# A change to a kernel

A Trainium2 kernel in raw Bass. Each change is traced through the code before it is run; then its result is given, and at the end why.

## The inputs

The reference program's inputs, by name, type and shape:

~~~text
x: float32 [3125, 256]
src: int32 [50000]
dst: int32 [50000]
edge_weight: float32 [50000]
L1_gnn_W_gc: float32 [256, 256]
L1_gnn_b_gc: float32 [256]
L1_gnn_W_res: float32 [256, 256]
L1_gnn_b_res: float32 [256]
L1_gnn_Wg: float32 [256, 64]
L1_gnn_bg: float32 [64]
L1_gnn_w1: float32 [64, 256, 512]
L1_gnn_b1: float32 [64, 512]
L1_gnn_w2: float32 [64, 512, 256]
L1_gnn_b2: float32 [64, 256]
L1_gnn_gamma: float32 [256]
L1_gnn_beta: float32 [256]
L2_gnn_betas: float32 [4]
L3_gnn_W1: float32 [256, 256]
L3_gnn_a_src1: float32 [4, 64]
L3_gnn_a_dst1: float32 [4, 64]
L3_gnn_b1: float32 [256]
L3_gnn_W2: float32 [256, 256]
L3_gnn_a_src2: float32 [4, 64]
L3_gnn_a_dst2: float32 [4, 64]
L3_gnn_b2: float32 [256]
L3_gnn_W3: float32 [256, 256]
L3_gnn_a_src3: float32 [4, 64]
L3_gnn_a_dst3: float32 [4, 64]
L3_gnn_b3: float32 [256]
~~~

## The kernel

This version passes the check below. Parts that the changes do not touch are left out, as marked.

~~~python
from contextlib import ExitStack
import concourse.bass as bass
from concourse import mybir
ALU = mybir.AluOpType
ACT = mybir.ActivationFunctionType
AX = mybir.AxisListType
F32 = mybir.dt.float32
BF16 = mybir.dt.bfloat16
I32 = mybir.dt.int32
U32 = mybir.dt.uint32
ds = bass.ds
P = 128
N = 3125
NB = -(-N // P)
NP = NB * P
LAST = N - (NB - 1) * P
D = 256
DH = D // 2
E = 50000
J = -(-E // P)
J += -J % 4
TAIL = E - (P - 1) * J
G = 4
GE = G * P
U = 6
NG = (E + NB * (GE - 1)) // GE
T = NG * G
SPARE = T * P
# ... lines 29 to 32 left out
LN_EPS = 1e-5
# ... lines 34 to 45 left out
EXPERTS = 64
# ... lines 47 to 53 left out
def tagged(nc, name):
    return f"{name}_{nc.next_id()}"
class Shared:
    pass
class Semaphores:
    def __init__(self, nc):
        self.nc, self.held = nc, []
# ... lines 61 to 69 left out
class Chain:
    def __init__(self, eng, sem, base=0):
        self.eng, self.sem, self.base, self.n = eng, sem, base, 0
    def mark(self, ins):
        self.n += 1
        ins.then_inc(self.sem, 1)
        return ins
    def done(self, ins):
        self.mark(ins)
        self.eng.wait_ge(self.sem, self.base + self.n)
# ... lines 80 to 109 left out
class Numbers:
    def __init__(self, nc, eng, table, name, top=NB - 1, ring=U):
        self.eng, self.table, self.top, self.ring = eng, table, top, ring
        self.regs = [eng.alloc_register(tagged(nc, f"{name}{n}_")) for n in range(2 * ring)]
    def load(self, i):
        self.eng.load(self.regs, self.table[:, ds(i * self.ring, 2 * self.ring)])
# ... lines 116 to 120 left out
def rows(dram):
    return dram.rearrange("(b p) c -> p b c", p=P)
def b3(ap, n):
    return ap.unsqueeze(2).to_broadcast([ap.shape[0], ap.shape[1], n])
def mid(ap, n):
    return ap.unsqueeze(1).to_broadcast([ap.shape[0], n, ap.shape[1]])
def load_inputs(nc, k, a):
    with Semaphores(nc) as sem, ExitStack() as ctx:
        s_clear = sem("s_clear")
        s_iota = sem("s_iota")
# ... lines 131 to 145 stand in the diff
                nc.vector.memset(padrec[:, :, 3:4], SPARE).then_inc(s_pad, 1)
                nc.vector.memset(k.ones[:, :], 1.0)
                nc.vector.memset(k.zero[:, :], 0.0)
                dve.wait_ge(s_iota, 2)
                nc.vector.tensor_scalar(k.ident[:, :], k.iota[:, :], pcol[:, 0:1], None, ALU.is_equal).then_inc(s_const, 1)
                nc.vector.tensor_scalar(k.identb[:, :], k.iota[:, :], pcol[:, 0:1], None, ALU.is_equal).then_inc(s_const, 1)
                nc.vector.tensor_scalar(k.tri[:, :], k.iota[:, :], pcol[:, 0:1], None, ALU.is_gt).then_inc(s_const, 1)
            @block.gpsimd
            def _(pool):
                nc.gpsimd.iota(k.iota[:, :], [[1, P]], base=0, channel_multiplier=0,
                               allow_small_or_imprecise_dtypes=True).then_inc(s_iota, 1)
                nc.gpsimd.iota(pcol[:, :], [[0, 1]], base=0, channel_multiplier=1,
# ... lines 158 to 175 stand in the diff
        sb = lambda n, s, d: ctx.enter_context(nc.sbuf_tensor(tagged(nc, n), s, d))
        s_chain = sem("s_chain")
        s_cnt = sem("s_cnt")
        s_tot = sem("s_tot")
        s_gb = sem("s_gb")
        s_gbd = sem("s_gbd")
        blk_i = sb("blk_i", [P, 2, J], I32)
        blk = sb("blk", [P, 2, J], F32)
        loc_i = sb("loc_i", [P, 2, J], I32)
        loc = sb("loc", [P, 2, J], F32)
        mask = sb("mask", [P, NK, 2, J], BF16)
        cnt = sb("cnt", [P, NK, 2], F32)
        bnum = sb("bnum", [P, NK], F32)
        scan = sb("scan", [P, 2, J], F32)
        pos = sb("pos", [P, 2, J], F32)
        onesj = sb("onesj", [P, J], F32)
        gi = sb("gi", [P, 2, NK], I32)
        gf = sb("gf", [P, 2, NK], F32)
        gend = sb("gend", [P, 2, NK], F32)
        offs = sb("offs", [P, 2, NK], F32)
        gb_f = sb("gb_f", [P, 2], F32)
        gb_i = sb("gb_i", [P, 2], I32)
# ... lines 198 to 204 stand in the diff
        with nc.Block() as block:
            @block.gpsimd
            def _(pool):
                nc.gpsimd.iota(bnum[:, :], [[1, NK]], base=0, channel_multiplier=0,
                               allow_small_or_imprecise_dtypes=True).then_inc(s_cnt, 1)
            @block.vector
            def _(dve):
                c = Chain(dve, s_chain)
# ... lines 213 to 221 left out
                with dve.Fori(0, NK) as b:
# ... lines 223 to 226 left out
                nc.vector.tensor_reduce(cnt[:, :, :], mask[:, :, :, :], AX.X, ALU.add).then_inc(s_cnt, 1)
# ... lines 228 to 262 left out
                c.done(nc.vector.tensor_scalar(pos[:, :, :], pos_i[:, :, :], float(T), None, ALU.mult))
                c.done(nc.vector.tensor_tensor(pos[:, :, :], pos[:, :, :], tile_i[:, :, :], ALU.add))
                c.done(nc.vector.scalar_tensor_tensor(out=pos[:, :, :], in0=mask[:, NB, :, :], scalar=float(SPARE),
                                                      in1=pos[:, :, :], op0=ALU.mult, op1=ALU.add))
                for n, col in ((0, 4), (1, 3)):
                    c.mark(nc.vector.tensor_scalar(R[:, :, col], pos[:, n, :], float(SPARE), None, ALU.min))
                c.mark(nc.vector.tensor_scalar(R[:, :, 0], k.keys[:, 1, :], float(NP - 1), None, ALU.min))
                c.mark(nc.vector.tensor_copy(R[:, :, 2].bitcast(F32), k.wts[:, :]))
                c.mark(nc.vector.tensor_copy(R[:, :, 1].bitcast(F32), loc[:, 0, :]))
                dve.wait_ge(s_chain, c.n)
            @block.tensor
            def _(pe):
                pe.wait_ge(s_cnt, NK + 2)
                c2 = cnt[:, :, :].rearrange("p b k -> p (b k)")
                nc.tensor.matmul(pref[:, :], k.tri[:, :], c2, start=True, stop=True)
                nc.tensor.matmul(tot[:, :], k.ones[:, 0:P], c2, start=True, stop=True).then_inc(s_tot, 1)
            @block.sync
            def _(sp):
                sp.wait_ge(s_gb, 1)
                for n in range(2):
                    sp.dma_start(k.gb_d[n, :, :], gb_i[:, n:n + 1]).then_inc(s_gbd, 16)
                sp.wait_ge(s_gbd, 32)
# ... lines 285 to 306 stand in the diff
                zeros = k.acc[:, :, :].rearrange("p b c -> p (b c)")
                fwd = k.fwd_d.rearrange("(p t) c -> p (t c)", p=P)
                chunk = T * W_FWD // FILLS
                for n in range(FILLS):
                    sp.dma_start(fwd[:, n * chunk:(n + 1) * chunk], zeros[:, 0:chunk]).then_inc(s_zeroed, 16)
                for t in range(0, MT, NB):
# ... lines 313 to 368 stand in the diff
        q = k.sems
        nth = lambda t: turn * NG + t
        use = lambda i, j: turn * uses(j) + i
        rec = sb("rec", [P, U, G, 4], I32)
        hs = sb("hs", [P, U, G, width], F32)
# ... lines 374 to 376 left out
        with nc.Block() as block:
            @block.sync
            def _(sp):
                def step(i, j):
                    t = i * U + j
                    if not (isinstance(i, int) and i == 0):
                        sp.wait_ge(q.gather[j], use(i, j) * (16 * G))
                        sp.sem_inc(q.gate_sp, 1)
                        sp.wait_ge(q.oh, nth(t - U + 1))
                        sp.sem_inc(q.gate_sp, 1)
                    sp.dma_start(rec[:, j, :, :], k.rec_d[:, ds(t * G, G), :]).then_inc(q.rec[j], 16)
                pipeline(sp, step, 0)
            @block.gpsimd
            def _(pool):
                def step(i, j):
# ... lines 392 to 395 left out
                    pool.sem_inc(q.gate_pool, 1)
                    for g in range(G):
                        nc.gpsimd.indirect_dma_start(
                            out=hs[:, j, g, :], out_offset=None, in_=table,
                            in_offset=bass.IndirectOffsetOnAxis(ap=rec[:, j, g, 0:1], axis=0)).then_inc(q.gather[j], 16)
                pipeline(pool, step, 0)
            @block.vector
            def _(dve):
# ... lines 404 to 406 left out
                def step(i, j):
                    if now := lagged(i, j, 0):
# ... lines 409 to 412 left out
                        nc.vector.tensor_tensor(oh[:, j % 2, :, :], mid(k.iota[:, :], G),
                                                b3(recf[:, j, :, 1], P), ALU.is_equal).then_inc(q.oh, 1)
# ... lines 415 to 435 left out
def send_messages(nc, k):
    with Semaphores(nc) as sem, ExitStack() as ctx:
        sb = lambda n, s, d=F32: ctx.enter_context(nc.sbuf_tensor(tagged(nc, n), s, d))
# ... lines 439 to 447 left out
        s_sent = [sem(f"s_sent{j}") for j in range(U)]
# ... lines 449 to 457 left out
        with nc.Block() as block:
            @block.sync
            def _(sp):
                def step(i, j):
                    t = i * U + j
                    if not (isinstance(i, int) and i == 0):
                        sp.wait_ge(s_sent[j], i * (16 * G))
                        sp.sem_inc(s_gate_sp, 1)
                    sp.dma_start(rec[:, j, :, :], k.rec_d[:, ds(t * G, G), :]).then_inc(s_rec[j], 16)
                pipeline(sp, step, 0)
            @block.gpsimd
            def _(pool):
                def step(i, j):
                    t = i * U + j
                    pool.wait_ge(s_msg, t + 1)
                    pool.sem_inc(s_gate_pool, 1)
                    for g in range(G):
                        nc.gpsimd.indirect_dma_start(
                            out=k.fwd_d, out_offset=bass.IndirectOffsetOnAxis(ap=rec[:, j, g, 3:4], axis=0),
                            in_=msg[:, j, g, :], in_offset=None, bounds_check=SPARE - 1,
                                oob_is_err=False).then_inc(s_sent[j], 16)
                pipeline(pool, step, 0)
                for j in range(U):
                    pool.wait_ge(s_sent[j], uses(j) * (16 * G))
            @block.vector
            def _(dve):
# ... lines 484 to 486 left out
                def step(i, j):
                    if now := lagged(i, j, 0):
# ... lines 489 to 492 left out
                        V.tensor_tensor(oh[:, j, :, :], mid(k.iota[:, :], G), b3(recf[:, j, :, 1], P), ALU.is_equal).then_inc(s_oh, 1)
                    if last := lagged(i, j, 1):
                        i1, j1, t = last
                        V.tensor_scalar(loc[:, j1 % 2, :], rec[:, j1, :, 0], P - 1, None, ALU.bitwise_and).then_inc(s_loc, 1)
                        if not (isinstance(t, int) and t < U):
                            dve.wait_ge(s_sent[j1], i1 * (16 * G))
# ... lines 499 to 501 left out
                        V.tensor_tensor(msg[:, j1, :, 0:DH], psM[:, j1 % 2, :].rearrange("p (g c) -> p g c", g=G),
                                        b3(recf[:, j1, :, 2], DH), ALU.mult).then_inc(s_msg, 1)
                pipeline(dve, step, 1)
            @block.scalar
            def _(act):
                def step(i, j):
                    t = i * U + j
                    act.wait_ge(s_turned, t + 1)
                    if not (isinstance(i, int) and i == 0):
                        act.wait_ge(s_got, t - U + 1)
                    nc.scalar.activation(ohT[:, j, :, :].rearrange("p g e -> p (g e)"), psT[:, j % 2, :], ACT.Copy).then_inc(s_ohT, 1)
                pipeline(act, step, 0)
# ... lines 514 to 536 left out
def receive_messages(nc, k, accF):
    with Semaphores(nc) as sem, ExitStack() as ctx:
        sb = lambda n, s, d=F32: ctx.enter_context(nc.sbuf_tensor(tagged(nc, n), s, d))
        cols = DH + 1
        q = k.sems
# ... lines 542 to 552 left out
        s_clear = sem("s_clear")
# ... lines 554 to 557 left out
        with nc.Block() as block:
            @block.sync
            def _(sp):
                def step(i, j):
                    t = i * U + j
                    if not (isinstance(i, int) and i == 0):
                        sp.wait_ge(q.gather[j], i * (16 * G))
                        sp.sem_inc(q.gate_sp, 1)
                        sp.wait_ge(s_msg, t - U + 1)
                        sp.sem_inc(q.gate_sp, 1)
                    sp.dma_start(rec[:, j, :, :], k.rec_d[:, ds(t * G, G), :]).then_inc(q.rec[j], 16)
                    if not (isinstance(i, int) and i == 0):
                        sp.wait_ge(s_vF, t - U + 1)
                        sp.sem_inc(q.gate_sp, 1)
                    sp.dma_start(fw[:, j, :, :], fwd[:, ds(t * G, G), :]).then_inc(s_fw[j], 16)
                pipeline(sp, step, 0)
            @block.gpsimd
            def _(pool):
                def step(i, j):
# ... lines 577 to 580 left out
                    pool.sem_inc(q.gate_pool, 1)
                    for g in range(G):
                        nc.gpsimd.indirect_dma_start(
                            out=hs[:, j, g, :], out_offset=None, in_=k.tab_bwd,
                            in_offset=bass.IndirectOffsetOnAxis(ap=rec[:, j, g, 0:1], axis=0)).then_inc(q.gather[j], 16)
                pipeline(pool, step, 0)
            @block.vector
            def _(dve):
                V = nc.vector
                V.memset(k.acc[:, :, :], 0.0).then_inc(s_clear, 1)
                V.memset(accF[:, :, :], 0.0).then_inc(s_clear, 1)
                V.memset(msg[:, :, :, :], 1.0).then_inc(s_clear, 1)
                dve.wait_ge(s_clear, 3)
                blocks = Numbers(nc, dve, k.gb[:, 0, :], "block")
                blocksF = Numbers(nc, dve, k.gb[:, 1, :], "blockF")
                def step(i, j):
                    if now := lagged(i, j, 0):
# ... lines 598 to 609 left out
                        V.tensor_tensor(msg[:, j % 2, :, 0:DH], hs[:, j, :, :], b3(recf[:, j, :, 2], DH), ALU.mult).then_inc(s_msg, 1)
# ... lines 611 to 644 left out
def weighted_means(nc, k, a):
    send_messages(nc, k)
    with ExitStack() as ctx:
        sem = lambda n: ctx.enter_context(nc.semaphore(tagged(nc, n)))
# ... lines 649 to 652 left out
        with nc.Block() as block:
            @block.vector
            def _(dve):
                c = Chain(dve, s_deg)
                parts = ((0, k.acc, DH), (1, accF, 0))
                for key, v, _ in parts:
                    c.mark(nc.vector.tensor_scalar(k.deg[:, key, :], v[:, :, DH], 1.0, None, ALU.max))
                dve.wait_ge(s_deg, c.n)
                c.done(nc.vector.reciprocal(rdeg[:, :, :], k.deg[:, :, :]))
                for key, v, _ in parts:
                    c.mark(nc.vector.tensor_tensor(v[:, :, 0:DH], v[:, :, 0:DH], b3(rdeg[:, key, :], DH), ALU.mult))
                dve.wait_ge(s_deg, c.n)
                for key, v, lo in parts:
                    c.mark(nc.vector.tensor_tensor(k.X[:, :, lo:lo + DH], k.X[:, :, lo:lo + DH], v[:, :, 0:DH], ALU.add))
def block_steps(eng, step, lag):
    step(0)
    with eng.Fori(1, NB) as b:
# ... lines 670 to 672 left out
def paired_blocks(eng, step, lag):
    for b in range(3):
        step(b, b % 2)
    with eng.Fori(1, (NB - 1) // 2) as i:
        step(i * 2 + 1, 1)
        step(i * 2 + 2, 0)
    for b in range(NB, NB + lag):
        step(b, b % 2)
def block_before(b, lag):
    if isinstance(b, int) and not 0 <= b - lag < NB:
# ... lines 683 to 689 stand in the diff
        s_sd = sem("s_sd")
        s_rs = sem("s_rs")
        s_st = sem("s_st")
        root = sb("root", [P, 2, NB], F32)
        rs = sb("rs", [P, 2, NB], F32)
        with nc.Block() as block:
            @block.scalar
            def _(act):
                nc.scalar.activation(root[:, :, :], k.deg[:, :, :], ACT.Sqrt).then_inc(s_sd, 1)
            @block.vector
            def _(dve):
                dve.wait_ge(s_sd, 1)
                nc.vector.reciprocal(rs[:, :, :], root[:, :, :]).then_inc(s_rs, 1)
                dve.wait_ge(s_rs, 1)
                nc.vector.tensor_tensor(k.acc[:, :, 0:D], k.H[:, :, 0:D], b3(rs[:, 1, :], D), ALU.mult).then_inc(s_rs, 1)
            @block.sync
            def _(sp):
                sp.wait_ge(s_rs, 2)
                sp.dma_start(rows(k.tab_gc), k.acc[:, :, 0:D]).then_inc(s_st, 16)
                sp.wait_ge(s_st, 16)
# ... lines 710 to 737 left out
        with nc.Block() as block:
            @block.sync
            def _(sp):
                for n, w in enumerate((a["L1_gnn_W_gc"], a["L1_gnn_W_res"])):
                    sp.dma_start(W[:, n, :, :], w.rearrange("(c p) n -> p c n", p=P)).then_inc(s_w, 16)
                sp.dma_start(Wg[:, :, :], a["L1_gnn_Wg"].rearrange("(c p) n -> p c n", p=P)).then_inc(s_w, 16)
                for n, v in enumerate((a["L1_gnn_b_gc"], a["L1_gnn_b_res"])):
                    sp.dma_start(bias2[:, n, :], v.unsqueeze(0)).then_inc(s_w, 16)
                sp.dma_start(bg[:, :], a["L1_gnn_bg"].unsqueeze(0)).then_inc(s_w, 16)
            @block.vector
            def _(dve):
                dve.wait_ge(s_w, 6 * 16)
                nc.vector.tensor_tensor(bias[:, :], bias2[:, 0, :], bias2[:, 1, :], ALU.add).then_inc(s_bias, 1)
                def step(b):
                    if not (isinstance(b, int) and b == NB):
                        if not (isinstance(b, int) and b == 0):
                            dve.wait_ge(s_t1, b)
                        nc.vector.tensor_scalar(mh[:, 0, :], pick(k.acc, b, slice(0, D)).rearrange("p a c -> p (a c)"),
                                                rs[:, 0, ds(b, 1)], None, ALU.mult).then_inc(s_ms, 1)
# ... lines 757 to 767 left out
            def _(act):
                def step(b):
                    if not (isinstance(b, int) and b == NB):
                        if not (isinstance(b, int) and b == 0):
                            act.wait_ge(s_t1, b)
                            act.sem_inc(s_gate, 1)
# ... lines 774 to 784 left out
                    if not (isinstance(b, int) and b == NB):
                        act.wait_ge(s_y, b + 1)
                        act.sem_inc(s_gate, 1)
                        nc.scalar.activation(pick(k.Y, b, slice(None)).rearrange("p a c -> p (a c)"), xs[:, :],
                                             ACT.Copy).then_inc(s_yc, 1)
                s_gate = sem("s_gate")
# ... lines 791 to 827 left out
def route(nc, k, a):
    with ExitStack() as ctx:
        sb = lambda n, s, d=F32: ctx.enter_context(nc.sbuf_tensor(tagged(nc, n), s, d))
        sem = lambda n: ctx.enter_context(nc.semaphore(tagged(nc, n)))
# ... lines 832 to 865 left out
        with nc.Block() as block:
            @block.gpsimd
            def _(pool):
                nc.gpsimd.iota(enum[:, :], [[1, EXPERTS]], base=0, channel_multiplier=0,
                               allow_small_or_imprecise_dtypes=True).then_inc(s_iota, 1)
                nc.gpsimd.iota(node[:, :], [[P, NB]], base=0, channel_multiplier=1,
                               allow_small_or_imprecise_dtypes=True).then_inc(s_iota, 1)
                nc.gpsimd.iota(beyond[:, :, :], [[0, 2], [0, NB]], base=MT * P, channel_multiplier=1,
                               allow_small_or_imprecise_dtypes=True).then_inc(s_iota, 1)
            @block.vector
            def _(dve):
# ... lines 877 to 898 left out
                V.tensor_tensor(ex[:, 0, :], top[:, 1, :], top[:, 0, :], ALU.subtract).then_inc(s_exp, 1)
# ... lines 900 to 942 left out
            def _(act):
                act.wait_ge(s_exp, 1)
                nc.scalar.activation(ex[:, 1, :], ex[:, 0, :], ACT.Exp).then_inc(s_exp, 1)
            @block.tensor
            def _(pe):
                pe.wait_ge(s_exp, 1)
                for n in range(NC):
                    r = flat(cnt)[:, n * CH:(n + 1) * CH]
                    nc.tensor.matmul(pre[:, n, 0:CH], k.tri[:, :], r, start=True, stop=True)
                    mm = nc.tensor.matmul(tot[:, n, 0:CH], k.ones[:, 0:P], r, start=True, stop=True)
                mm.then_inc(s_pre, 1)
            @block.sync
            def _(sp):
                sp.wait_ge(s_et, 1)
                sp.dma_start(k.et_d, et_i[:, :]).then_inc(s_etd, 16)
                sp.wait_ge(s_etd, 16)
                sp.dma_start(k.et[:, UE:UE + P], k.et_d.rearrange("p a -> (p a)").unsqueeze(0)).then_inc(s_etd, 16)
                sp.wait_ge(s_etd, 32)
    RING = 5
    with ExitStack() as ctx:
        sb = lambda n, s, d=F32: ctx.enter_context(nc.sbuf_tensor(tagged(nc, n), s, d))
        sem = lambda n: ctx.enter_context(nc.semaphore(tagged(nc, n)))
        s_row = [sem(f"s_row{n}") for n in range(RING)]
        s_put = [sem(f"s_put{n}") for n in range(RING)]
        s_gate = sem("s_gate")
        row = sb("row", [P, RING, D])
        to = sb("to", [P, RING, 2], I32)
        with nc.Block() as block:
            @block.vector
            def _(dve):
                with dve.Fori(0, NB // RING) as i:
                    for n in range(RING):
                        b = i * RING + n
                        dve.wait_ge(s_put[n], i * 32)
                        nc.vector.tensor_copy(row[:, n:n + 1, :], pick(k.Y, b, slice(None))).then_inc(s_row[n], 1)
                        nc.vector.tensor_copy(to[:, n:n + 1, :], pick(k.slot_put, b, slice(None))).then_inc(s_row[n], 1)
            @block.gpsimd
            def _(pool):
                with pool.Fori(0, NB // RING) as i:
                    for n in range(RING):
                        pool.wait_ge(s_row[n], i * 2 + 2)
                        pool.sem_inc(s_gate, 1)
                        for m in range(TOP_K):
                            nc.gpsimd.indirect_dma_start(
                                out=k.xbuf, out_offset=bass.IndirectOffsetOnAxis(ap=to[:, n, m:m + 1], axis=0),
                                in_=row[:, n, :], in_offset=None, bounds_check=MT * P - 1,
                                oob_is_err=False).then_inc(s_put[n], 16)
                for n in range(RING):
                    pool.wait_ge(s_put[n], NB // RING * 32)
def experts(nc, k, a):
    with ExitStack() as ctx:
        sb = lambda n, s, d=F32: ctx.enter_context(nc.sbuf_tensor(tagged(nc, n), s, d))
        sem = lambda n: ctx.enter_context(nc.semaphore(tagged(nc, n)))
# ... lines 996 to 1009 left out
        s_gate = sem("s_gate")
# ... lines 1011 to 1027 left out
        with nc.Block() as block:
            @block.sync
            def _(sp):
                sp.dma_start(b1[:, :], a["L1_gnn_b1"]).then_inc(s_b1, 16)
                tiles = Numbers(nc, sp, k.et[:, :], "expert", EXPERTS - 1, UE)
                def step(i, n):
                    t = i * UE + n
                    e = tiles.at(n, 0)
                    if late(t, UE):
                        sp.wait_ge(s_h, t - UE + 1)
                        sp.sem_inc(s_gate, 1)
                    sp.dma_start(x[:, n, :], k.xbuf_t[ds(t, 1), :, :].rearrange("a p c -> (a p) c")).then_inc(s_x[n], 16)
                    sp.dma_start(w1[:, n, :, :], a["L1_gnn_w1"][ds(e, 1), :, :].rearrange("a (c p) h -> p (a c) h", p=P)).then_inc(s_w[n], 16)
                    if late(t, UE):
                        sp.wait_ge(s_y, t - UE + 1)
                        sp.sem_inc(s_gate, 1)
                    sp.dma_start(w2[:, n, :, :], a["L1_gnn_w2"][ds(e, 1), :, :].rearrange("a (c p) h -> p (a c) h", p=P)).then_inc(s_w[n], 16)
                    if late(t, UE):
                        sp.wait_ge(s_ys, t - UE + 1)
                        sp.sem_inc(s_gate, 1)
                    sp.dma_start(b2[:, n, :], a["L1_gnn_b2"][ds(e, 1), :].rearrange("a c -> (a c)").partition_broadcast(P)).then_inc(s_w[n], 16)
                pipeline(sp, step, 0, MT, tiles, UE)
            @block.gpsimd
            def _(pool):
                def step(i, n):
                    t = i * UE + n
                    pool.wait_ge(s_ys, t + 1)
                    pool.sem_inc(s_gate2, 1)
                    pool.dma_start(k.ybuf_t[ds(t, 1), :, :].rearrange("a p c -> (a p) c"), y[:, n, :]).then_inc(s_out[n], 16)
                pipeline(pool, step, 0, MT, ring=UE)
                for n in range(UE):
                    pool.wait_ge(s_out[n], MT // UE * 16)
# ... lines 1060 to 1134 left out
def combine(nc, k, a):
    RING = 5
    with ExitStack() as ctx:
        sb = lambda n, s, d=F32: ctx.enter_context(nc.sbuf_tensor(tagged(nc, n), s, d))
        sem = lambda n: ctx.enter_context(nc.semaphore(tagged(nc, n)))
# ... lines 1140 to 1142 left out
        s_gate = sem("s_gate")
# ... lines 1144 to 1151 left out
        mean = sb("mean", [P, D])
        var = sb("var", [P, D])
# ... lines 1154 to 1156 left out
        with nc.Block() as block:
            @block.sync
            def _(sp):
                for n, v in enumerate((a["L1_gnn_gamma"], a["L1_gnn_beta"])):
                    sp.dma_start(aff[:, n, :], v.partition_broadcast(P)).then_inc(s_gb, 16)
            @block.gpsimd
            def _(pool):
                with pool.Fori(0, NB // RING) as i:
                    for n in range(RING):
                        pool.wait_ge(s_from[n], i + 1)
                        pool.sem_inc(s_gate, 1)
                        for m in range(TOP_K):
                            nc.gpsimd.indirect_dma_start(
                                out=row[:, n, m, :], out_offset=None, in_=k.ybuf,
                                in_offset=bass.IndirectOffsetOnAxis(ap=frm[:, n, m:m + 1], axis=0)).then_inc(s_get[n], 16)
            @block.vector
            def _(dve):
# ... lines 1174 to 1188 left out
                c.done(V.tensor_scalar(mean[:, :], ps[:, 0, 0:D], 1.0 / N, None, ALU.mult))
                c.done(V.tensor_tensor(Yf, Yf, mid(mean[:, :], NB), ALU.subtract))
                dve.wait_ge(s_sum, 2)
                c.done(V.tensor_scalar(var[:, :], ps[:, 1, 0:D], 1.0 / N, BN_EPS, ALU.mult, ALU.add))
                dve.wait_ge(s_sd, 1)
                c.done(V.reciprocal(var[:, :], std[:, :]))
                dve.wait_ge(s_gb, 32)
                c.done(V.tensor_tensor(var[:, :], var[:, :], aff[:, 0, :], ALU.mult))
                c.done(V.tensor_tensor(Yf, Yf, mid(var[:, :], NB), ALU.mult))
                c.done(V.tensor_tensor(Yf, Yf, mid(aff[:, 1, :], NB), ALU.add))
                c.done(V.tensor_tensor(k.X[:, :, :], k.X[:, :, :], Yf, ALU.add))
            @block.scalar
            def _(act):
                act.wait_ge(s_bn, 2)
                nc.scalar.activation(k.acc[:, :, 0:D], Yf, ACT.Square).then_inc(s_sq, 1)
                act.wait_ge(s_bn, 3)
                nc.scalar.activation(std[:, :], var[:, :], ACT.Sqrt).then_inc(s_sd, 1)
            @block.tensor
            def _(pe):
                for n, (src, wait) in enumerate(((k.Y, (s_add, 2 * NB)), (k.acc, (s_sq, 1)))):
                    pe.wait_ge(*wait)
                    nc.tensor.matmul(ps[:, n, 0:D], k.ones[0:LAST, 0:P], src[0:LAST, NB - 1, 0:D], start=True, stop=False)
                    for b in range(NB - 1):
# ... lines 1212 to 1218 stand in the diff
        q = k.sems
        HN = sb("HN", [P, NB, D])
        betas = sb("betas", [P, L2_LAYERS])
        peak = sb("peak", [P, NB])
        ss = sb("ss", [P, NB])
# ... lines 1224 to 1234 left out
        rec = sb("rec", [P, U, G, 4], I32)
# ... lines 1236 to 1260 left out
            def _(sp):
                sp.dma_start(betas[:, :], a["L2_gnn_betas"].partition_broadcast(P)).then_inc(s_beta, 16)
                sp.wait_ge(s_beta, 16)
            @block.vector
            def _(dve):
                nc.vector.memset(k.H[:, :, D + 1:W_AGNN], 1.0)
        with nc.Fori(0, L2_LAYERS) as layer:
            with nc.Block() as block:
                @block.scalar
                def _(act):
                    nc.scalar.activation(HN[:, :, :], k.H[:, :, 0:D], ACT.Square).then_inc(s_sq, 1)
                    act.wait_ge(s_node, layer * 5 + 2)
                    nc.scalar.activation(rn[:, :], ss[:, :], ACT.Sqrt).then_inc(s_sq, 1)
# ... lines 1274 to 1286 left out
                def _(sp):
                    sp.wait_ge(s_node, layer * 5 + 3)
                    sp.dma_start(rows(k.tab_agnn), k.H[:, :, 0:W_AGNN]).then_inc(s_tab, 16)
                    sp.wait_ge(s_tab, layer * 16 + 16)
                    sp.sem_inc(q.gate_sp, 1)
            with nc.Block() as block:
# ... lines 1293 to 1296 left out
                def _(sp):
                    def step(i, j):
                        t = i * U + j
                        if not (isinstance(i, int) and i == 0):
                            sp.wait_ge(q.gather[j], use(i, j) * (16 * G))
                            sp.sem_inc(q.gate_sp, 1)
                            sp.wait_ge(q.oh, nth(t - U + 1))
                            sp.sem_inc(q.gate_sp, 1)
                        sp.dma_start(rec[:, j, :, :], k.rec_d[:, ds(t * G, G), :]).then_inc(q.rec[j], 16)
                    pipeline(sp, step, 0)
                @block.gpsimd
                def _(pool):
                    def step(i, j):
# ... lines 1310 to 1313 left out
                        pool.sem_inc(q.gate_pool, 1)
                        for g in range(G):
                            nc.gpsimd.indirect_dma_start(
                                out=hs[:, j, g, :], out_offset=None, in_=k.tab_agnn,
                                in_offset=bass.IndirectOffsetOnAxis(ap=rec[:, j, g, 0:1], axis=0)).then_inc(q.gather[j], 16)
                    pipeline(pool, step, 0)
                @block.vector
                def _(dve):
                    V = nc.vector
                    blocks = Numbers(nc, dve, k.gb[:, 0, :], "block")
                    def step(i, j):
# ... lines 1325 to 1335 left out
                        if old:
# ... lines 1337 to 1339 left out
                            V.tensor_tensor(tt[:, h3, :], lg[:, h3, :], psQ[:, 0:G], ALU.subtract).then_inc(q.tt, 1)
# ... lines 1341 to 1359 left out
                        if mid_:
                            dve.wait_ge(q.b, flow(t2) + 1)
                            dve.wait_ge(q.ev, flow(t2) + 1)
                            dve.sem_inc(q.gate_dve, 1)
# ... lines 1364 to 1377 left out
                        if mid_:
                            dve.wait_ge(q.m, flow(t2) + 1)
                            V.tensor_tensor(df[:, h2:h2 + 1], at, mn[:, h2:h2 + 1], ALU.subtract).then_inc(q.df, 1)
                        weighted(2, 3)
                        if mid_:
                            dve.wait_ge(q.df, flow(t2) + 1)
                            dve.sem_inc(q.gate_dve, 1)
# ... lines 1385 to 1460 left out
            with nc.Block() as block:
                @block.vector
                def _(dve):
                    c = Chain(dve, s_end, layer * 4)
                    V = nc.vector
                    c.done(V.tensor_scalar(ss[:, :], k.acc[:, :, D + 1], 1e-16, None, ALU.add))
                    c.done(V.reciprocal(rn[:, :], ss[:, :]))
                    c.done(V.tensor_tensor(HN[:, :, :], k.acc[:, :, 0:D], b3(rn[:, :], D), ALU.mult))
                    c.mark(V.tensor_scalar(k.H[:, :, 0:D], HN[:, :, :], 0.0, None, ALU.max))
        s_x = sem("s_x")
        with nc.Block() as block:
            @block.vector
            def _(dve):
# ... lines 1474 to 1480 stand in the diff
        q = k.sems
        W = sb("W", [P, L3_LAYERS, 2, W_GAT + HEADS])
        att = sb("att", [P, 2, L3_LAYERS, D])
        prod = sb("prod", [P, 2, 2, D])
# ... lines 1485 to 1487 left out
        sp_ = sb("sp", [P, NB, 2, HEADS])
        smax = sb("smax", [P, NB, HEADS])
        part = sb("part", [P, NB, HEADS])
        heads = sb("heads", [P, 1], I32)
# ... lines 1492 to 1548 left out
            def _(pool):
                nc.gpsimd.iota(node[:, :], [[P, NB]], base=0, channel_multiplier=1,
                               allow_small_or_imprecise_dtypes=True).then_inc(s_first, 1)
# ... lines 1552 to 1565 left out
        with nc.Fori(0, L3_LAYERS) as layer:
            with ExitStack() as node:
# ... lines 1568 to 1571 left out
                with nc.Block() as block:
# ... lines 1573 to 1575 left out
                    def _(dve):
                        V = nc.vector
                        V.tensor_copy(bnow[:, :], bcol[:, ds(layer, 1), :].rearrange("p a c -> p (a c)")).then_inc(s_bn, 1)
                        def step(b, slot):
                            if now := block_before(b, 0):
# ... lines 1581 to 1583 left out
                                V.tensor_tensor(xs[:, slot, :].rearrange("p (h c) -> p h c", h=HEADS),
                                                row(k.acc, b0, W_GAT).rearrange("p (h c) -> p h c", h=HEADS)[:, :, 0:C_HEAD],
                                                b3(row(den, b0, HEADS), C_HEAD), ALU.mult).then_inc(s_xs, 1)
                            if old := block_before(b, 2):
# ... lines 1588 to 1590 left out
                                V.tensor_copy(pick(sp_, b2, 0, slice(None)).rearrange("p a c -> p (a c)"),
                                              psH[:, slot, W_GAT:W_GAT + HEADS]).then_inc(s_h, 1)
# ... lines 1593 to 1611 left out
                    def _(pool):
                        pool.wait_ge(s_xs, nth(NB))
                        pool.sem_inc(q.gate_pool, 1)
                        nc.gpsimd.memset(k.acc[:, LB:, :], 0.0)
# ... lines 1616 to 1648 left out
                    def _(sp):
                        sp.wait_ge(s_node, layer * 11 + 5)
                        sp.dma_start(rows(k.tab_gat), k.H[:, :, :]).then_inc(s_tab, 16)
                        sp.wait_ge(s_tab, layer * 16 + 16)
                        sp.sem_inc(q.gate_sp, 1)
            with ExitStack() as grp:
# ... lines 1655 to 1681 left out
                with nc.Block() as block:
# ... lines 1683 to 1690 left out
                    def _(sp):
                        def step(i, j):
                            t = i * U + j
                            if not (isinstance(i, int) and i == 0):
                                sp.wait_ge(q.gather[j], use(i, j) * (16 * G))
                                sp.sem_inc(q.gate_sp, 1)
                                sp.wait_ge(q.oh, nth(t - U + 1))
                                sp.sem_inc(q.gate_sp, 1)
                            sp.dma_start(rec[:, j, :, :], k.rec_d[:, ds(t * G, G), :]).then_inc(q.rec[j], 16)
                        pipeline(sp, step, 0)
                    @block.gpsimd
                    def _(pool):
                        def step(i, j):
# ... lines 1704 to 1707 left out
                            pool.sem_inc(q.gate_pool, 1)
                            for g in range(G):
                                nc.gpsimd.indirect_dma_start(
                                    out=hs[:, j, g, :], out_offset=None, in_=k.tab_gat,
                                    in_offset=bass.IndirectOffsetOnAxis(ap=rec[:, j, g, 0:1], axis=0)).then_inc(q.gather[j], 16)
                        pipeline(pool, step, 0)
                    @block.vector
                    def _(dve):
                        V = nc.vector
                        blocks = Numbers(nc, dve, k.gb[:, 0, :], "block")
                        def step(i, j):
# ... lines 1719 to 1755 left out
                            if old:
                                dve.wait_ge(s_lg, own(t) * 2 + 2)
                                V.tensor_tensor(g3(t3), g3(t2_), q3[:, :, 1, :], ALU.subtract).then_inc(q.tt, 1)
# ... lines 1759 to 1780 left out
                            if mid_:
# ... lines 1782 to 1784 left out
                                V.tensor_tensor(df[:, h2, :], at(peak), top[:, h2, :], ALU.subtract).then_inc(q.df, 1)
# ... lines 1786 to 1788 left out
                                dve.sem_inc(q.gate_dve, 1)
# ... lines 1790 to 1802 left out
                    def _(act):
                        def step(i, j):
# ... lines 1805 to 1825 left out
                            if now:
# ... lines 1827 to 1836 left out
                                nc.scalar.activation(oh[:, j, :, :].rearrange("p g e -> p (g e)"), away[:, :, :].rearrange("p g e -> p (g e)"),
                                                     ACT.Relu, bias=1.0, scale=-1.0).then_inc(q.oh, 1)
# ... lines 1839 to 1893 left out
                def _(dve):
                    c = Chain(dve, s_end, layer * 2)
                    c.done(nc.vector.tensor_scalar(smax[:, :, :], A4[:, :, :, C_HEAD], 1e-30, None, ALU.max))
                    c.mark(nc.vector.reciprocal(den[:, :, :], smax[:, :, :]))
# ... lines 1898 to 1900 left out
        with nc.Block() as block:
            @block.scalar
            def _(act):
                act.wait_ge(s_norm, 2)
                nc.scalar.activation(k.acc[:, :, 0:D], F, ACT.Square).then_inc(s_sq, 1)
                act.wait_ge(s_norm, 3)
                nc.scalar.activation(rt[:, :], nrm[:, :], ACT.Sqrt).then_inc(s_sq, 1)
# ... lines 1908 to 1923 left out
def build(nc, a, stop=99):
    with ExitStack() as ctx:
        sb = lambda n, s, d: ctx.enter_context(nc.sbuf_tensor(tagged(nc, n), s, d))
        k = Shared()
        k.X = sb("X", [P, NB, D], F32)
        k.H = sb("H", [P, NB, W_ROW], F32)
# ... lines 1930 to 1939 left out
        k.rec_d = nc.dram_tensor("rec_d", (P, T, 4), I32).ap()
        k.rec_rows = k.rec_d.rearrange("p t c -> (p t) c")
        k.fwd_d = nc.dram_tensor("fwd_d", (SPARE, W_FWD), F32).ap()
        k.gb_d = nc.dram_tensor("gb_d", (2, P, 1), I32).ap()
        k.tab_bwd = nc.dram_tensor("tab_bwd", (NP, DH), F32).ap()
# ... lines 1945 to 1951 left out
        k.et_d = nc.dram_tensor("et_d", (P, 1), I32).ap()
        sem = lambda n: ctx.enter_context(nc.semaphore(n))
        q = k.sems = Shared()
# ... lines 1955 to 1969 left out
        q.e = sem("s_e")
        q.msg3 = sem("s_msg3")
        q.ln = sem("s_ln")
        q.ln_sq = sem("s_ln_sq")
# ... lines 1974 to 1979 stand in the diff
        k.norms = 0
# ... lines 1981 to 1992 stand in the diff
                msb = lambda n, s, d: moe.enter_context(nc.sbuf_tensor(n, s, d))
                k.Y = msb("Y", [P, NB, D], F32)
                k.gate = msb("gate", [P, TOP_K, NB], F32)
                k.slot_put = msb("slot_put", [P, NB, TOP_K], I32)
                k.slot_get = msb("slot_get", [P, NB, TOP_K], I32)
                k.et = msb("et", [1, P + 2 * UE], I32)
                with nc.sbuf_tensor("logits", [P, NB, EXPERTS], F32) as logits:
# ... lines 2000 to 2009 left out
def store(nc, k, a):
    with ExitStack() as ctx:
        s_out = ctx.enter_context(nc.semaphore(tagged(nc, "s_out")))
        with nc.Block() as block:
            @block.sync
            def _(sp):
                sp.dma_start(rows(a["out"][0:(NB - 1) * P, :]), k.X[:, 0:NB - 1, :]).then_inc(s_out, 16)
                sp.dma_start(a["out"][(NB - 1) * P:N, :], k.X[0:LAST, NB - 1, :]).then_inc(s_out, 16)
                sp.wait_ge(s_out, 32)
# ... lines 2019 to 2035 left out
~~~

## The check

Each version is built for the chip and then run in the instruction-level simulator with its race detector on. The run must end, and the outputs must be finite and agree with the reference within bounds. A version can fail by a data race, a semaphore race, a deadlock, NaN or inf, wrong values, a read of memory that it has not written, or a refusal by the build. The simulator fills memory that was never written with NaN and refuses most reads of bytes that still belong to an earlier tile.

## Change 1, to the kernel above

~~~diff
--- before.py
+++ after.py
@@ -131,15 +131,15 @@
         s_const = sem("s_const")
         s_in = sem("s_in")
         s_pad = sem("s_pad")
-        s_padout = sem("s_padout")
-        padrec = ctx.enter_context(nc.sbuf_tensor(tagged(nc, "padrec"), [P, T, 4], I32))
+        q = k.sems
+        padrec = k.padrec
         pcol = k.pcol
         with nc.Block() as block:
             @block.vector
             def _(dve):
-                nc.vector.memset(k.X[:, NB - 1, :], 0.0).then_inc(s_clear, 1)
                 nc.vector.memset(k.keys[:, :, :], NP).then_inc(s_clear, 1)
                 nc.vector.memset(k.wts[:, :], 0.0).then_inc(s_clear, 1)
+                nc.vector.memset(k.X[:, NB - 1, :], 0.0).then_inc(s_clear, 1)
                 nc.vector.memset(padrec[:, :, :], 0).then_inc(s_pad, 1)
                 dve.wait_ge(s_pad, 1)
                 nc.vector.memset(padrec[:, :, 1:2].bitcast(F32), NOWHERE).then_inc(s_pad, 1)
@@ -158,18 +158,17 @@
                                allow_small_or_imprecise_dtypes=True).then_inc(s_iota, 1)
             @block.sync
             def _(sp):
-                sp.dma_start(k.X[:, 0:NB - 1, :], rows(a["x"][0:(NB - 1) * P, :])).then_inc(s_in, 16)
                 sp.wait_ge(s_clear, 3)
-                sp.dma_start(k.X[0:LAST, NB - 1, :], a["x"][(NB - 1) * P:N, :]).then_inc(s_in, 16)
                 for n, key in enumerate((a["dst"], a["src"])):
                     sp.dma_start(k.keys[0:P - 1, n, :], key[0:(P - 1) * J].rearrange("(p j) -> p j", j=J)).then_inc(s_in, 16)
                     sp.dma_start(k.keys[P - 1:P, n, 0:TAIL], key[(P - 1) * J:E].unsqueeze(0)).then_inc(s_in, 16)
                 sp.dma_start(k.wts[0:P - 1, :], a["edge_weight"][0:(P - 1) * J].rearrange("(p j) -> p j", j=J)).then_inc(s_in, 16)
                 sp.dma_start(k.wts[P - 1:P, 0:TAIL], a["edge_weight"][(P - 1) * J:E].unsqueeze(0)).then_inc(s_in, 16)
+                sp.dma_start(k.X[:, 0:NB - 1, :], rows(a["x"][0:(NB - 1) * P, :])).then_inc(q.x, 16)
+                sp.dma_start(k.X[0:LAST, NB - 1, :], a["x"][(NB - 1) * P:N, :]).then_inc(q.x, 16)
                 sp.wait_ge(s_pad, 3)
-                sp.dma_start(k.rec_d, padrec[:, :, :]).then_inc(s_padout, 16)
-                sp.wait_ge(s_in, 8 * 16)
-                sp.wait_ge(s_padout, 16)
+                sp.dma_start(k.rec_d, padrec[:, :, :]).then_inc(q.padout, 16)
+                sp.wait_ge(s_in, 6 * 16)
 def sort_edges(nc, k):
     NK = NB + 1
     with Semaphores(nc) as sem, ExitStack() as ctx:
@@ -198,7 +197,6 @@
         pos_i = sb("pos_i", [P, 2, J], I32)
         tile_i = sb("tile_i", [P, 2, J], I32)
         R = sb("R", [P, J, 5], I32)
-        slot = sb("slot", [P, 2, G, 5], I32)
         pref = ctx.enter_context(nc.psum_tensor(tagged(nc, "pref"), [P, NK * 2], F32))
         tot = ctx.enter_context(nc.psum_tensor(tagged(nc, "tot"), [P, NK * 2], F32))
         le = sb("le", [P, 2, NB], F32)
@@ -285,22 +283,21 @@
                 for n in range(2):
                     sp.dma_start(k.gb[:, n, U:U + P], k.gb_d[n, :, :].rearrange("g k -> k g")).then_inc(s_gbd, 16)
                 sp.wait_ge(s_gbd, 64)
-        s_slot = [sem(f"s_slot{n}") for n in range(2)]
+        AHEAD = 8
+        BATCHES = J // AHEAD
         s_sent = [sem(f"s_sent{n}") for n in range(2)]
-        s_gate = sem("s_gate")
-        Rf = R[:, :, :].rearrange("p j c -> p (j c)")
-        STEPS = J // (2 * G)
+        norm = Norm(nc, k, sb)
         s_zero = sem("s_zero")
         s_zeroed = sem("s_zeroed")
         with nc.Block() as block:
             @block.vector
             def _(dve):
                 nc.vector.memset(k.acc[:, :, :], 0.0).then_inc(s_zero, 1)
-                with dve.Fori(0, STEPS) as i:
-                    for n in range(2):
-                        dve.wait_ge(s_sent[n], i * (16 * G))
-                        nc.vector.tensor_copy(slot[:, n, :, :].rearrange("p g c -> p (g c)"),
-                                              Rf[:, ds((i * 2 + n) * (G * 5), G * 5)]).then_inc(s_slot[n], 1)
+                dve.wait_ge(k.sems.x, 32)
+                norm.on_vector(dve)
+            @block.scalar
+            def _(act):
+                norm.on_scalar(act)
             @block.sync
             def _(sp):
                 sp.wait_ge(s_zero, 1)
@@ -313,56 +310,63 @@
                     n = min(NB, MT - t)
                     sp.dma_start(rows(k.xbuf[t * P:(t + n) * P, :]), k.acc[:, 0:n, 0:D]).then_inc(s_zeroed, 16)
                 sp.wait_ge(s_zeroed, (-(-MT // NB) + FILLS) * 16)
+                sp.wait_ge(k.sems.ln_h, norm.n * 2 + 2)
+                sp.dma_start(rows(k.tab_bwd), k.H[:, :, DH:D]).then_inc(k.sems.ln_st, 16)
+                sp.wait_ge(k.sems.ln_st, 16)
             @block.gpsimd
             def _(pool):
-                with pool.Fori(0, STEPS) as i:
-                    for n in range(2):
-                        pool.wait_ge(s_slot[n], i + 1)
-                        pool.sem_inc(s_gate, 1)
-                        for g in range(G):
-                            nc.gpsimd.indirect_dma_start(
-                                out=k.rec_rows, out_offset=bass.IndirectOffsetOnAxis(ap=slot[:, n, g, 4:5], axis=0),
-                                in_=slot[:, n, g, 0:4], in_offset=None, bounds_check=SPARE - 1,
-                                oob_is_err=False).then_inc(s_sent[n], 16)
+                pool.wait_ge(k.sems.padout, 16)
+                for n in range(BATCHES):
+                    if n > 1:
+                        pool.wait_ge(s_sent[n % 2], n // 2 * (16 * AHEAD))
+                    for j in range(n * AHEAD, (n + 1) * AHEAD):
+                        nc.gpsimd.indirect_dma_start(
+                            out=k.rec_rows, out_offset=bass.IndirectOffsetOnAxis(ap=R[:, j, 4:5], axis=0),
+                            in_=R[:, j, 0:4], in_offset=None, bounds_check=SPARE - 1, oob_is_err=False).then_inc(s_sent[n % 2], 16)
                 for n in range(2):
-                    pool.wait_ge(s_sent[n], STEPS * 16 * G)
-def layernorm(nc, k, write):
+                    pool.wait_ge(s_sent[n], (BATCHES + 1 - n) // 2 * (16 * AHEAD))
+class Norm:
+    def __init__(self, nc, k, sb):
+        self.nc, self.k = nc, k
+        self.n = k.norms
+        k.norms += 1
+        self.sq = sb("sq", [P, NB, D], F32)
+        self.mean = sb("mean", [P, NB], F32)
+        self.var = sb("var", [P, NB], F32)
+        self.rstd = sb("rstd", [P, NB], F32)
+    def on_vector(self, dve):
+        nc, k, q, n = self.nc, self.k, self.k.sems, self.n
+        sq, mean, var, rstd = self.sq, self.mean, self.var, self.rstd
+        c = Chain(dve, q.ln, n * 6)
+        Hf = k.H[:, :, 0:D]
+        c.done(nc.vector.tensor_reduce(mean[:, :], k.X[:, :, :], AX.X, ALU.add))
+        c.done(nc.vector.tensor_scalar(mean[:, :], mean[:, :], 1.0 / D, None, ALU.mult))
+        c.done(nc.vector.tensor_tensor(Hf, k.X[:, :, :], b3(mean[:, :], D), ALU.subtract))
+        dve.wait_ge(q.ln_sq, n + 1)
+        c.done(nc.vector.tensor_reduce(var[:, :], sq[:, :, :], AX.X, ALU.add))
+        c.done(nc.vector.tensor_scalar(var[:, :], var[:, :], 1.0 / D, LN_EPS, ALU.mult, ALU.add))
+        dve.wait_ge(q.ln_sd, n + 1)
+        c.done(nc.vector.reciprocal(rstd[:, :], mean[:, :]))
+        nc.vector.tensor_tensor(sq[:, :, :], Hf, b3(rstd[:, :], D), ALU.mult).then_inc(q.ln_h, 1)
+    def on_scalar(self, act):
+        nc, k, q, n = self.nc, self.k, self.k.sems, self.n
+        sq, mean, var = self.sq, self.mean, self.var
+        act.wait_ge(q.ln, n * 6 + 3)
+        nc.scalar.activation(sq[:, :, :], k.H[:, :, 0:D], ACT.Square).then_inc(q.ln_sq, 1)
+        act.wait_ge(q.ln, n * 6 + 5)
+        nc.scalar.activation(mean[:, :], var[:, :], ACT.Sqrt).then_inc(q.ln_sd, 1)
+        act.wait_ge(q.ln_h, n * 2 + 1)
+        nc.scalar.activation(k.H[:, :, 0:D], sq[:, :, :], ACT.Relu).then_inc(q.ln_h, 1)
+def layernorm(nc, k):
     with ExitStack() as ctx:
-        sb = lambda n, s, d: ctx.enter_context(nc.sbuf_tensor(tagged(nc, n), s, d))
-        q = k.sems
-        n = k.norms
-        k.norms += 1
-        sq = sb("sq", [P, NB, D], F32)
-        mean = sb("mean", [P, NB], F32)
-        var = sb("var", [P, NB], F32)
-        rstd = sb("rstd", [P, NB], F32)
+        norm = Norm(nc, k, lambda n, s, d: ctx.enter_context(nc.sbuf_tensor(tagged(nc, n), s, d)))
         with nc.Block() as block:
             @block.vector
             def _(dve):
-                c = Chain(dve, q.ln, n * 6)
-                Hf = k.H[:, :, 0:D]
-                c.done(nc.vector.tensor_reduce(mean[:, :], k.X[:, :, :], AX.X, ALU.add))
-                c.done(nc.vector.tensor_scalar(mean[:, :], mean[:, :], 1.0 / D, None, ALU.mult))
-                c.done(nc.vector.tensor_tensor(Hf, k.X[:, :, :], b3(mean[:, :], D), ALU.subtract))
-                dve.wait_ge(q.ln_sq, n + 1)
-                c.done(nc.vector.tensor_reduce(var[:, :], sq[:, :, :], AX.X, ALU.add))
-                c.done(nc.vector.tensor_scalar(var[:, :], var[:, :], 1.0 / D, LN_EPS, ALU.mult, ALU.add))
-                dve.wait_ge(q.ln_sd, n + 1)
-                c.done(nc.vector.reciprocal(rstd[:, :], mean[:, :]))
-                nc.vector.tensor_tensor(sq[:, :, :], Hf, b3(rstd[:, :], D), ALU.mult).then_inc(q.ln_h, 1)
+                norm.on_vector(dve)
             @block.scalar
             def _(act):
-                act.wait_ge(q.ln, n * 6 + 3)
-                nc.scalar.activation(sq[:, :, :], k.H[:, :, 0:D], ACT.Square).then_inc(q.ln_sq, 1)
-                act.wait_ge(q.ln, n * 6 + 5)
-                nc.scalar.activation(mean[:, :], var[:, :], ACT.Sqrt).then_inc(q.ln_sd, 1)
-                act.wait_ge(q.ln_h, n * 2 + 1)
-                nc.scalar.activation(k.H[:, :, 0:D], sq[:, :, :], ACT.Relu).then_inc(q.ln_h, 1)
-            @block.sync
-            def _(sp):
-                if write:
-                    sp.wait_ge(q.ln_h, n * 2 + 2)
-                    sp.wait_ge(q.ln_st, 16 * write(sp, q.ln_st))
+                norm.on_scalar(act)
 def sum_messages(nc, k, turn, table, width):
     with ExitStack() as ctx:
         sb = lambda n, s, d: ctx.enter_context(nc.sbuf_tensor(tagged(nc, n), s, d))
@@ -683,7 +687,7 @@
         return None
     return (b - lag,)
 def graph_conv(nc, k, a):
-    layernorm(nc, k, None)
+    layernorm(nc, k)
     with ExitStack() as ctx:
         sb = lambda n, s, d: ctx.enter_context(nc.sbuf_tensor(tagged(nc, n), s, d))
         sem = lambda n: ctx.enter_context(nc.semaphore(tagged(nc, n)))
@@ -1212,7 +1216,7 @@
                         mm = nc.tensor.matmul(ps[:, n, 0:D], k.ones[:, 0:P], src[:, b, 0:D], start=False, stop=(b == NB - 2))
                     mm.then_inc(s_sum, 1)
 def attention_by_angle(nc, k, a):
-    layernorm(nc, k, None)
+    layernorm(nc, k)
     with ExitStack() as ctx:
         sb = lambda n, s, d=F32: ctx.enter_context(nc.sbuf_tensor(tagged(nc, n), s, d))
         sem = lambda n: ctx.enter_context(nc.semaphore(tagged(nc, n)))
@@ -1474,7 +1478,7 @@
                 nc.vector.tensor_tensor(k.X[:, :, :], k.X[:, :, :], k.H[:, :, 0:D], ALU.add).then_inc(s_x, 1)
                 dve.wait_ge(s_x, 1)
 def graph_attention(nc, k, a):
-    layernorm(nc, k, None)
+    layernorm(nc, k)
     with ExitStack() as ctx:
         sb = lambda n, s, d=F32: ctx.enter_context(nc.sbuf_tensor(tagged(nc, n), s, d))
         sem = lambda n: ctx.enter_context(nc.semaphore(tagged(nc, n)))
@@ -1974,6 +1978,8 @@
         q.ln_sd = sem("s_ln_sd")
         q.ln_h = sem("s_ln_h")
         q.ln_st = sem("s_ln_st")
+        q.x = sem("s_x_in")
+        q.padout = sem("s_padout")
         q.gate_sp = sem("s_gate_sp")
         q.gate_pool = sem("s_gate_pool")
         q.gate_dve = sem("s_gate_dve")
@@ -1981,12 +1987,9 @@
         with ExitStack() as early:
             k.keys = early.enter_context(nc.sbuf_tensor(tagged(nc, "keys"), [P, 2, J], I32))
             k.wts = early.enter_context(nc.sbuf_tensor(tagged(nc, "wts"), [P, J], F32))
+            k.padrec = early.enter_context(nc.sbuf_tensor(tagged(nc, "padrec"), [P, T, 4], I32))
             load_inputs(nc, k, a)
             sort_edges(nc, k)
-        def write_halves(sp, s):
-            sp.dma_start(rows(k.tab_bwd), k.H[:, :, DH:D]).then_inc(s, 16)
-            return 1
-        layernorm(nc, k, write_halves)
         weighted_means(nc, k, a)
         if stop > 1:
             with ExitStack() as moe:
~~~

### Trace

**Step 1. The hunks in order.**
- load_inputs, first hunk: `s_padout` goes. `padrec` becomes `k.padrec`. The memset of `k.X[:, NB - 1, :]` moves to third place.
- load_inputs, sync: the X loads move behind the key and weight loads and count on `q.x`. The pad write counts on `q.padout`. The `s_in` wait drops from 8 to 6 transfers, and the pad wait leaves this block.
- sort_edges: `slot`, `s_slot`, `s_gate`, `Rf` and `STEPS` go. `AHEAD`, `BATCHES` and `norm` come in.
- Second block of sort_edges: Vector runs the norm, a Scalar stream is added, sync stores `tab_bwd`, and Pool scatters straight from `R`.
- `Norm` takes the body of `layernorm`; three callers lose their argument.
- build: `q.x`, `q.padout` and `k.padrec` are added, and the separate first norm goes.

**Step 2. Clearing and loading.** Three Vector memsets each add 1 to `s_clear`, and sync has `sp.wait_ge(s_clear, 3)` ahead of every load now. Only at 3 are keys, weights and the last block of X all cleared, so the new memset order is harmless. The loads on `s_in` are two for each of two keys plus two for weights: 6, or 96. `sp.wait_ge(s_in, 6 * 16)` needs all of them. Nothing else counts on `s_in`.

**Step 3. X in flight past the block.** Two loads give `q.x` 32 in all. Completion of the key loads proves nothing about X, whose loads are issued after them. Who reads X first? In the printed lines it is `tensor_reduce(mean..., k.X...)`, behind `dve.wait_ge(k.sems.x, 32)`. That is the full sum of both transfers, so an early increment of one cannot stand in for the other. `q.x` lives in build's context and not in load_inputs' `Semaphores`, so leaving that function does not release it. Apart from the norm's own subtraction, behind the same wait, later readers of X come after this block. The hidden lines of sort_edges' first block cannot be checked for X; its printed lines work on keys and its own buffers.

**Step 4. Pad records.** Is `padrec` released while its store is still reading? It is now entered on `early`, which closes after sort_edges. In there Pool executes `pool.wait_ge(k.sems.padout, 16)` before the first scatter, and the store adds exactly 16. So the source outlives the read, and the pad records in `rec_d` land before the scattered ones. The store itself still follows `sp.wait_ge(s_pad, 3)`.

**Step 5. Scatter counts.** `J` is 391 rounded to 392, so `BATCHES` is 49 with no remainder; j covers 0 to 391.
- n=0 and n=1: no wait, 8 DMAs each, 128 on each semaphore.
- n=2: waits `s_sent[0]` ≥ 128, which is batch 0 complete, with no other DMA on that semaphore.
- n=3: `s_sent[1]` ≥ 128.
- n=24: `s_sent[0]` ≥ 12·128, and batches 0, 2, ..., 22 are twelve.
- n=48: `s_sent[0]` ≥ 24·128, and batches 0 to 46 even are 24.

At the end: n=0 gives 50//2 = 25, n=1 gives 49//2 = 24. Even batches number 25 and odd ones 24. Each wait names the whole sum issued so far on its semaphore, so no partial mixture can satisfy it, and no value is out of reach.

**Step 6. Scatter operands.** `R[:, j, 4:5]` is one int32 per partition and `R[:, j, 0:4]` is four contiguous words; both take partitions from dim 0. The target row has four words. Is all of `R` written? The first block writes columns 4, 3, 0, 2 and 1 for every j and ends with `dve.wait_ge(s_chain, c.n)`. Nobody writes `R` afterwards, so removing the slot copies removes the need for the slot waits too. Padding edges carry SPARE, which exceeds `bounds_check=SPARE - 1` and is dropped. Sixteen DMAs of 128 rows may be outstanding, under the 24 that the gather rings allow.

The gate increment after the wait is gone as well. It guarded no data: `s_gate` appears in no wait. Printed code also issues a DMA directly after a wait, for example `sp.wait_ge(s_rs, 2)`, and the order comes from the wait.

**Step 7. The norm beside zeroing.** Vector clears `k.acc`, then reads X and writes `k.H`; Scalar touches H, sq, mean and var. Sync reads `k.acc` only until its final store. Disjoint buffers, then.

Chain values with n=0: sums 1, scaling 2, subtraction 3. Scalar waits `q.ln` ≥ 3, squares into `sq`, `ln_sq` 1. Vector waits that, reduces (4), scales (5). Scalar waits 5 and writes the root into `mean`, last read at chain value 3. Vector waits `ln_sd` 1, reciprocal (6), then multiplies into `sq`, `ln_h` 1. Scalar waits 1, Relu into H, `ln_h` 2. Every consumer waits for its producer, including those on the same engine through `c.done`.

**Step 8. The tab_bwd store.** `sp.wait_ge(k.sems.ln_h, norm.n * 2 + 2)` is 2, reached only by the Relu. The store of `k.H[:, :, DH:D]` adds 16 to `ln_st` and sync waits 16. Does `sq` die too early? It belongs to sort_edges' context, after the block in which its last reader raised `ln_h` to 2. Does a deadlock arise? Sync needs Vector and Scalar, Scalar and Vector wait for each other only in step 7's order, each for an increment that comes earlier in it, Vector also needs `q.x` from loads issued in the earlier block, and Pool needs only its own DMAs and `padout`. No cycle.

**Step 9. Names and later turns.** `k.sems` and `k.norms` are set before load_inputs is called. `norm.n` is 0 as before, so later norms keep their bases of 6 and 2. `sb` in sort_edges takes three arguments, as `Norm` calls it. The printed callers all use `layernorm(nc, k)`.

**Step 10. Space.** sort_edges now also holds `padrec` (T = 488, so 7808 bytes) and `sq` (25600) with small columns. Known large items: X 25600, mask 40768, eight J-sized pairs 25088, `R` 7840, keys and weights 4704. These make about 137 KB with the new ones. H and acc have hidden widths; each looks close to X in size, which would give about 190 to 200 KB against roughly 213 KB. The exact total cannot be formed, so this stays a small risk.

**Step 11. Weighing.** No race, cycle or miscount was found. The riskiest new access is the norm's read of X while its load may still be running, closed by `dve.wait_ge(k.sems.x, 32)`; next is the scatter over the pad store, closed by the `padout` wait. The remaining doubt is space and hidden lines. The forecast is a pass.

Verdict before the run: it passes the check (chance of passing: 83 in 100).

### Result

The version passed the check.

## Why change 1 passed

A near version failed with a semaphore race:

~~~text
SemaphoreRace: Pool (I-414) waits for semaphore $142 s_sent_304 >= 128, which can be met by Pool (I-366) (incremented it to 16), Pool (I-369) (incremented it to 32), Pool (I-372) (incremented it to 48), Pool (I-375) (incremented it to 64), Pool (I-378) (incremented it to 80), Pool (I-381) (incremented it to 96), Pool (I-384) (incremented it to 112), Pool (I-387) (incremented it to 128) and also by Pool (I-390) (incremented it to 144), Pool (I-393) (incremented it to 160), Pool (I-396) (incremented it to 176), Pool (I-399) (incremented it to 192), Pool (I-402) (incremented it to 208), Pool (I-405) (incremented it to 224), Pool (I-408) (incremented it to 240), Pool (I-411) (incremented it to 2 [cut]
~~~

From that version to this one:

~~~diff
--- before.py
+++ after.py
@@ -284,6 +284,7 @@
                     sp.dma_start(k.gb[:, n, U:U + P], k.gb_d[n, :, :].rearrange("g k -> k g")).then_inc(s_gbd, 16)
                 sp.wait_ge(s_gbd, 64)
-        s_sent = sem("s_sent")
         AHEAD = 8
+        BATCHES = J // AHEAD
+        s_sent = [sem(f"s_sent{n}") for n in range(2)]
         norm = Norm(nc, k, sb)
         s_zero = sem("s_zero")
@@ -316,11 +317,13 @@
             def _(pool):
                 pool.wait_ge(k.sems.padout, 16)
-                for j in range(J):
-                    if j % AHEAD == 0 and j > AHEAD:
-                        pool.wait_ge(s_sent, (j - AHEAD) * 16)
-                    nc.gpsimd.indirect_dma_start(
-                        out=k.rec_rows, out_offset=bass.IndirectOffsetOnAxis(ap=R[:, j, 4:5], axis=0),
-                        in_=R[:, j, 0:4], in_offset=None, bounds_check=SPARE - 1, oob_is_err=False).then_inc(s_sent, 16)
-                pool.wait_ge(s_sent, J * 16)
+                for n in range(BATCHES):
+                    if n > 1:
+                        pool.wait_ge(s_sent[n % 2], n // 2 * (16 * AHEAD))
+                    for j in range(n * AHEAD, (n + 1) * AHEAD):
+                        nc.gpsimd.indirect_dma_start(
+                            out=k.rec_rows, out_offset=bass.IndirectOffsetOnAxis(ap=R[:, j, 4:5], axis=0),
+                            in_=R[:, j, 0:4], in_offset=None, bounds_check=SPARE - 1, oob_is_err=False).then_inc(s_sent[n % 2], 16)
+                for n in range(2):
+                    pool.wait_ge(s_sent[n], (BATCHES + 1 - n) // 2 * (16 * AHEAD))
 class Norm:
     def __init__(self, nc, k, sb):
~~~

The scatter loop is the likeliest place to break: up to 16 indirect DMAs are in flight, and a throttle waits for the older eight while the younger eight are still running.

In the near version all of them raise one `s_sent`. At j = 16 its wait is `(j - AHEAD) * 16` = 128, with 16 DMAs issued. The message shows it: I-414 waits for 128, which I-366 to I-387 can meet, and also I-390 onward, up to the last printed, I-411. Increments of the second eight can stand in for the first eight. The rule comes from the message; the DMA page says likewise that a wait can pass early when two DMAs in flight share a semaphore.

This version alternates `s_sent[n % 2]`. At n = 2 the wait is 128 on `s_sent[0]`, on which only batch 0 has been issued; batch 1 counts on the other. At n = 48 it is 24·128, from 24 even batches. Each wait names everything issued so far on its semaphore, and the final ones, 25·128 and 24·128, do too.

The near throttle protects no rewritten bytes, since `R` is only read there, and its closing `J * 16` is a full sum. Data harm on a chip from that race is therefore not evident (not run).

The trace in hindsight. Step 5 decided it: it ran n = 0, 1, 2, 3, 24 and 48 and found each wait equal to the whole sum issued on its semaphore. Its totals recount: 25 even batches and 24 odd ones make 49, or 392 DMAs. Step 3 left out lines of the first sort_edges block open, and step 10 guessed the widths of `k.H` and `k.acc`; the pass settles that the build finds the space and that the checker sees no race on X. Step 7's handshake of the norm between Vector and Scalar is also borne out in the simulator.

To carry over. When a ring of buffers is replaced by a throttle over DMAs in flight, check that each wait equals the total issued so far on its semaphore, or that every increment beyond it is ordered after those it counts; if younger DMAs without that order already count on it, give alternating batches their own semaphores.
